# A change to a kernel

A Trainium2 kernel in Tile. Each change is traced through the code before it is run; then its result is given, and at the end why.

## The inputs

From the reference program:

~~~python
kernel_name = 'mk_gnn_ffn_d1_gnn_r8_6b59af'
~~~

The reference program's inputs, by name, type and shape:

~~~text
x: float32 [1250, 512]
src: int32 [20000]
dst: int32 [20000]
L0_gnn_Wq: float32 [512, 2048]
L0_gnn_bq: float32 [2048]
L0_gnn_Wk: float32 [512, 2048]
L0_gnn_bk: float32 [2048]
L0_gnn_Wv: float32 [512, 2048]
L0_gnn_bv: float32 [2048]
L0_gnn_Wskip: float32 [512, 2048]
L0_gnn_bskip: float32 [2048]
L0_gnn_Wlin: float32 [2048, 512]
L0_gnn_blin: float32 [512]
L0_gnn_gamma: float32 [512]
L0_gnn_beta: float32 [512]
L0_ffn_and_w1: float32 [160, 160]
L0_ffn_and_b1: float32 [160]
L0_ffn_and_w2: float32 [160, 160]
L0_ffn_and_b2: float32 [160]
L0_ffn_or_w1: float32 [160, 160]
L0_ffn_or_b1: float32 [160]
L0_ffn_or_w2: float32 [160, 160]
L0_ffn_or_b2: float32 [160]
L0_ffn_xor_w1: float32 [160, 160]
L0_ffn_xor_b1: float32 [160]
L0_ffn_xor_w2: float32 [160, 160]
L0_ffn_xor_b2: float32 [160]
~~~

## The kernel

This version passes the check below. Parts that the changes do not touch are left out, as marked.

~~~python
from contextlib import ExitStack
import concourse.bass as bass
import concourse.tile as tile
from concourse import mybir
from concourse._compat import with_exitstack
F = mybir.dt.float32
R = mybir.dt.float32r
H = mybir.dt.float16
B = mybir.dt.bfloat16
I = mybir.dt.int32
AF = mybir.ActivationFunctionType
OP = mybir.AluOpType
AX = mybir.AxisListType
N, D, NH, HC, E = 1250, 512, 4, 2048, 20000
KC = D // 128
TN = 125
NT = N // TN
GD = 8
EW = 128
NB = E // EW
NC, CN, CG = 4, 313, 44
NG = NC * CG
NQ = NG // 4
NS = NG * GD
NU = NS // 128
PAIRS = [(0,)] + [(t, t + 1) for t in range(1, NU, 2)]
EPS = 1e-5
BIG = 1e30
ROUND = float(1.5 * 2 ** 23)
def rows(ap, offset, pattern):
    return bass.AP(tensor=ap.tensor, offset=ap.offset + offset, ap=pattern)
@with_exitstack
def graph_ffn(ctx, tc, x, src, dst, WqT, WkT, WvT, WskT, Wlin, bias4, blin,
              gamma, beta, w1e, w2c, b2c, out):
    nc = tc.nc
    pe, act, dve, pool, sp = nc.tensor, nc.scalar, nc.vector, nc.gpsimd, nc.sync
    const = ctx.enter_context(tc.tile_pool(name="const", bufs=1))
    dram = ctx.enter_context(tc.tile_pool(name="dram", bufs=1, space=bass.MemoryType.DRAM))
    PS = bass.MemoryType.PSUM
    def copy_act(o, i, **k):
        act.activation(o, i, AF.Identity, **k)
    def mm3(o, lh, ll, rh, rl, first, last):
        pe.matmul(o, lh, rh, start=first, stop=False)
        pe.matmul(o, lh, rl, start=False, stop=False)
        pe.matmul(o, ll, rh, start=False, stop=last)
    table = dram.tile([N, 2 * D], H, name="table")
    dstp = dram.tile([NB + 2, EW], I, name="dstp")
    srcp = dram.tile([NB + 2, EW], I, name="srcp")
    pd = dram.tile([10, 128], F, name="pd")
    bnd = dram.tile([2, 256], F, name="bnd")
    reld = dram.tile([2, 128, EW], H, name="reld")
    idxT = const.tile([128, 256], I, name="idxT")
    jp = idxT[:, :128]
    pool.iota(jp, pattern=[[1, 128]], base=0, channel_multiplier=-1)
    identf = const.tile([128, 128], F, name="identf")
    dve.tensor_scalar(identf, jp, 0.0, None, op0=OP.is_equal)
    identh = const.tile([128, 128], H, name="identh")
    dve.tensor_scalar(identh, jp, 0.0, None, op0=OP.is_equal)
    pid = const.tile([128, 1], I, name="pid")
    pool.iota(pid, pattern=[[1, 1]], base=0, channel_multiplier=1)
    t8 = const.tile([128, 2], I, name="t8")
    dve.tensor_scalar(t8[:, 0:1], pid, 2, 7, op0=OP.logical_shift_right, op1=OP.bitwise_and)
    dve.tensor_scalar(t8[:, 1:2], pid, 3, None, op0=OP.bitwise_and)
    drow = const.tile([128, 1], F, name="drow")
    dve.tensor_copy(drow, t8[:, 0:1])
    hcol = const.tile([128, 1], F, name="hcol")
    dve.tensor_copy(hcol, t8[:, 1:2])
    h4 = const.tile([128, NH], F, name="h4")
    pool.iota(h4, pattern=[[1, NH]], base=0, channel_multiplier=0, allow_small_or_imprecise_dtypes=True)
    hmask = const.tile([128, NH], F, name="hmask")
    dve.tensor_scalar(hmask, h4, hcol, None, op0=OP.is_equal)
    s32 = const.tile([128, 4], I, name="s32")
    dve.tensor_scalar(s32[:, 0:1], pid, 31, None, op0=OP.bitwise_and)
    dve.tensor_scalar(s32[:, 1:2], pid, 5, None, op0=OP.logical_shift_right)
    s32f = const.tile([128, 2], F, name="s32f")
    dve.tensor_copy(s32f, s32[:, :2])
    selq = const.tile([128, 128], F, name="selq")
    pool.iota(selq, pattern=[[1, 32], [0, NH]], base=0, channel_multiplier=0, allow_small_or_imprecise_dtypes=True)
    dve.tensor_scalar(selq, selq, s32f[:, 0:1], None, op0=OP.is_equal)
    blk = const.tile([128, 4], F, name="blk")
    dve.tensor_scalar(blk, h4, s32f[:, 1:2], None, op0=OP.is_equal)
    zer = const.tile([128, 16], F, name="zer")
    dve.memset(zer, 0.0)
    g8 = const.tile([128, 2], F, name="g8")
    pool.iota(g8, pattern=[[128 * GD, 2]], base=0, channel_multiplier=GD, allow_small_or_imprecise_dtypes=True)
    d8 = const.tile([128, GD], F, name="d8")
    pool.iota(d8, pattern=[[1, GD]], base=0, channel_multiplier=0, allow_small_or_imprecise_dtypes=True)
    nthr = const.tile([128, 10], F, name="nthr")
    pool.iota(nthr, pattern=[[128, 10]], base=0, channel_multiplier=1, allow_small_or_imprecise_dtypes=True)
    w16 = const.tile([128, 4, 16], F, name="w16")
    pool.iota(w16, pattern=[[0, 4], [1, 16]], base=-16, channel_multiplier=0, allow_small_or_imprecise_dtypes=True)
    i16 = const.tile([128, 16], F, name="i16")
    pool.iota(i16, pattern=[[1, 16]], base=0, channel_multiplier=0, allow_small_or_imprecise_dtypes=True)
    gam = const.tile([128, D], F, name="gam")
    bet = const.tile([128, D], F, name="bet")
    w2b = const.tile([128, 480], F, name="w2b")
    b2b = const.tile([128, 2, 3], F, name="b2b")
    w18 = const.tile([18, 480], R, name="w18")
    bvW = const.tile([128, D], F, name="bvW")
    c0b = const.tile([128, D], F, name="c0b")
    slot = const.tile([128, 3, 16], F, name="slot")
    sloti = const.tile([128, 2, 16], I, name="sloti")
    seen = const.tile([1, 1], I, name="seen")
    sbT = const.tile([128, 4, NU], F, name="sbT")
    nrm = const.tile([128, NH, 2, 3], F, name="nrm")
    nrv = const.tile([128, 3, NH, 2], F, name="nrv")
    scA = const.tile([128, 2, NH], F, name="scA")
    scM = const.tile([128, 2, NH + 1], F, name="scM")
    scB = const.tile([128, 4, NH], F, name="scB")
    scR = const.tile([128, 3], F, name="scR")
    scO = const.tile([128, 2], F, name="scO")
    scZ = const.tile([128, NH], F, name="scZ")
    ubs = const.tile([128, KC, NH], F, name="ubs")
    bqk = const.tile([128, NH], F, name="bqk")
    XN = {c: const.tile([128, 2 * KC, 256], H, name=f"xn{c}") for c in range(2)}
    XV = {}
    m16 = ctx.enter_context(tc.tile_pool(name="m16", bufs=1, side="right"))
    mhi = m16.tile([128, KC, NH + 1, D], H, name="mhi")
    mlo = m16.tile([128, KC, NH + 1, D], H, name="mlo")
    a16p = ctx.enter_context(ExitStack())
    a16 = a16p.enter_context(tc.tile_pool(name="a16", bufs=1, side="right"))
    ahi = a16.tile([128, KC, NH, D], H, name="ahi")
    alo = a16.tile([128, KC, NH, D], H, name="alo")
    wb16 = a16.tile([128, KC, 2, NH], H, name="wb16")
    psp = ctx.enter_context(ExitStack())
    ps = psp.enter_context(tc.tile_pool(name="ps", bufs=1, space=PS))
    stg = ctx.enter_context(ExitStack())
    st = stg.enter_context(tc.tile_pool(name="st", bufs=4, side="left"))
    s1p = stg.enter_context(ExitStack())
    s1 = s1p.enter_context(tc.tile_pool(name="s1", bufs=1, side="left"))
    ones = st.tile([128, 128], F, name="ones", bufs=1)
    dve.memset(ones, 1.0)
    def bank(k, shape, dt=F):
        return ps.tile(shape, dt, name=f"b{k}" if k < 7 else "misc")
    squares = []
    def load_pair(w, r0, side, sq, bias=(), diag=None):
        raw = st.tile([128, 2, D], F, name="raw", bufs=3)
        sp.dma_start(raw, w[r0:r0 + 256, :].rearrange("(t p) d -> p t d", p=128))
        if diag is not None:
            for t in range(2):
                v = raw[:, t, (diag + t) * 128:(diag + t + 1) * 128]
                dve.tensor_add(v, v, identf)
        hi = st.tile([128, 2, D], R, name=side + "hi")
        lo = st.tile([128, 2, D], R, name=side + "lo")
        copy_act(hi, raw)
        (pool if w in (WskT,Wlin) else dve).tensor_sub(lo, raw, hi.bitcast(F))
        squares.append((raw, sq))
        for b in bias:
            bias_sum(b[0], raw, *b[1:])
        return hi, lo
    def square():
        while squares:
            raw, sq = squares.pop(0)
            jk = st.tile([128, 2 * D], B, name="jk", bufs=1)
            act.activation(jk, raw.rearrange("p t d -> p (t d)"), AF.Square, accum_out=sq)
    bqs = st.tile([128, NH, KC, 16], R, name="bqs", bufs=1)
    bks = st.tile([128, NH, KC, 16], R, name="bks", bufs=1)
    blr = st.tile([1, D], F, name="blr", bufs=1)
    pool.dma_start(blr, blin)
    brow = s1.tile([64, 128], F, name="pk")
    pool.dma_start(brow, bias4)
    last = s1.tile([1, NB], I, name="last")
    pool.dma_start(last, rows(dst, EW - 1, [[E, 1], [EW, NB]]))
    NPAD = (NB + 2) * EW - E
    pool.dma_start(dstp.rearrange("(o a) b -> o (a b)", o=1)[:, :E], dst.rearrange("(o a) -> o a", o=1))
    pool.dma_start(srcp.rearrange("(o a) b -> o (a b)", o=1)[:, :E], src.rearrange("(o a) -> o a", o=1))
    padi = s1.tile([1, 2, 2 * EW], I, name="cur")
    pool.memset(padi[:, 0], 2000)
    pool.memset(padi[:, 1], 0)
    for k, e in enumerate((dstp, srcp)):
        pool.dma_start(e.rearrange("(o a) b -> o (a b)", o=1)[:, E:], padi[:, k, :NPAD])
    pcol = bank(7, [128, 64])
    pe.transpose(pcol, brow, identf[:64, :64])
    colf = s1.tile([128, 4, NH, KC], F, name="colf")
    dve.tensor_copy(colf.rearrange("p a b c -> p (a b c)"), pcol)
    zb = s1.tile([128, NH * KC * 16], F, name="oth")
    dve.memset(zb, 0.0)
    for v, tl in ((0, bqs), (1, bks)):
        dve.tensor_copy(tl.rearrange("p a b c -> p (a b c)"), zb)
        for h in range(NH):
            r = 8 * v + 2 * h
            dve.tensor_copy(tl[:, h, :, r], colf[:, v, h, :])
            dve.tensor_sub(tl[:, h, :, r + 1], colf[:, v, h, :], tl.bitcast(F)[:, h, :, r])
    def bias_sum(acc, raw, v, h, c):
        for t in range(2):
            b = colf[:, v, h, c + t:c + t + 1]
            if h == c == t == 0:
                dve.tensor_scalar(acc, raw[:, t], b, None, op0=OP.mult)
            else:
                dve.scalar_tensor_tensor(acc, raw[:, t], b, acc, op0=OP.mult, op1=OP.add)
    bsq = s1.tile([128, 3, NH, KC], F, name="bsq")
    dve.tensor_mul(bsq[:, :2], colf[:, :2], colf[:, :2])
# ... lines 193 to 196 left out
    bqc = s1.tile([128, NH], F, name="bqc")
    dve.tensor_reduce(bqc, bsq[:, 2], axis=AX.X, op=OP.add)
    def bound(dst, k, a, b):
        t = s1.tile([128, 4], F, name="bnd", bufs=2)
        ti = t.bitcast(I)
        dve.tensor_mul(t[:, 0:1], a, b)
        dve.tensor_scalar(t[:, 0:1], t[:, 0:1], 1e-30, 1e30, op0=OP.max, op1=OP.min)
        dve.tensor_scalar(ti[:, 1:2], ti[:, 0:1], 23, None, op0=OP.logical_shift_right)
        dve.tensor_scalar(ti[:, 1:2], ti[:, 1:2], 129.0, None, op0=OP.add)
        di = dst.bitcast(I)
        dve.tensor_scalar(di[:, 1, k:k + 1], ti[:, 1:2], 1, 23, op0=OP.logical_shift_right,
                          op1=OP.logical_shift_left)
        dve.tensor_scalar(di[:, 0, k:k + 1], di[:, 1, k:k + 1], -1.0, float((254 + 15) << 23), op0=OP.mult,
                          op1=OP.add)
    def sums(src_, n, k=7):
        p = bank(k, [128, n])
        pe.matmul(p, ones, src_, start=True, stop=True)
        return p
    def newton(v, y, a):
        dve.tensor_scalar(y.bitcast(I), v.bitcast(I), 1, None, op0=OP.logical_shift_right)
        dve.tensor_scalar(y.bitcast(I), y.bitcast(I), -1.0, float(0x5F3759DF), op0=OP.mult, op1=OP.add)
        c = 1.0
        for _ in range(3):
            if v.shape[-1] == 1:
                dve.scalar_tensor_tensor(a, y, v, y, op0=OP.mult, op1=OP.mult)
            else:
                dve.tensor_mul(a, y, y)
                dve.tensor_mul(a, a, v)
            dve.scalar_tensor_tensor(y, a, 3.0 * c * c, y, op0=OP.subtract, op1=OP.mult)
            c *= -2.0 * c * c
        return 1.0 / c
    def norm_in():
        XS = {}
        def load(b):
            if b < NT // 2:
                XS[b] = s1.tile([TN, 2, D], F, name="xs", bufs=2)
                pool.dma_start(XS[b], x[2 * b * TN:2 * (b + 1) * TN, :].rearrange("(t p) d -> p t d", p=TN))
# ... lines 234 to 236 left out
        for b in range(NT // 2):
            mv = s1.tile([TN, 2, 2], F, name="mv", bufs=2)
            nr = s1.tile([TN, 3, 2], F, name="nr", bufs=2)
            xs = XS.pop(b)
            for k in range(2):
                bs = s1.tile([TN, 6], F, name="bs", bufs=2)
# ... lines 243 to 250 left out
            pk = s1.tile([TN, 2, 2, D], H, name="pk")
# ... lines 252 to 258 left out
    def plan():
        g16 = s1.tile([128, 128], F, name="g16")
        pool.iota(g16, pattern=[[1, 16], [0, GD]], base=0, channel_multiplier=0, allow_small_or_imprecise_dtypes=True)
        gq = s1.tile([128, 3], I, name="gq")
        dve.tensor_scalar(gq[:, 0:1], pid, 15, None, op0=OP.bitwise_and)
        dve.tensor_scalar(gq[:, 1:2], pid, 4, None, op0=OP.logical_shift_right)
        dve.tensor_scalar(gq[:, 2:3], pid, 7, None, op0=OP.bitwise_and)
        gf = s1.tile([128, 3], F, name="gf")
        dve.tensor_copy(gf, gq)
        dve.tensor_scalar(g16, g16, gf[:, 0:1], None, op0=OP.is_equal)
        gm = s1.tile([128, 8], F, name="gm")
        dve.tensor_scalar(gm, d8, gf[:, 1:2], None, op0=OP.is_equal)
        ck = s1.tile([NC * GD, 8], F, name="ck")
        cki = s1.tile([NC * GD, 2], I, name="cki")
        dve.tensor_scalar(cki[:, 0:1], pid[:NC * GD, :], 3, None, op0=OP.logical_shift_right)
        dve.tensor_scalar(cki[:, 1:2], pid[:NC * GD, :], 7, None, op0=OP.bitwise_and)
        dve.tensor_copy(ck[:, 0:2], cki)
        dve.tensor_scalar(ck[:, 2:3], ck[:, 0:1], float(-CN), float(N), op0=OP.mult, op1=OP.add)
        dve.tensor_scalar(ck[:, 2:3], ck[:, 2:3], float(CN), -1.0, op0=OP.min, op1=OP.add)
        dve.tensor_sub(ck[:, 2:3], ck[:, 2:3], ck[:, 1:2])
        dve.tensor_scalar(ck[:, 4:8], h4[:NC * GD, :], ck[:, 0:1], None, op0=OP.is_equal)
        cn = s1.tile([NC, 1], F, name="cn")
        dve.tensor_scalar(cn, pid[:NC, :], float(CN), None, op0=OP.mult)
        dm = s1.tile([128, GD], F, name="dm")
        dve.tensor_scalar(dm, d8, gf[:, 2:3], None, op0=OP.is_equal)
        lastf = s1.tile([1, NB], F, name="junk")
        dve.tensor_copy(lastf, last)
        pb = bank(6, [128, NB])
        pe.matmul(pb, ones[:1, :], lastf, start=True, stop=True)
        lb = s1.tile([128, NB], H, name="lb")
        copy_act(lb, pb)
        junk = s1.tile([128, NB], F, name="junk")
        yield
        def count(o, e, thr):
            w = e.shape[-1]
            dve.scalar_tensor_tensor(junk[:, :w], e, thr, one_w[:, :w], op0=OP.is_lt, op1=OP.mult, accum_out=o)
        one_w = s1.tile([128, NB], B, name="one_w")
        dve.memset(one_w, 1.0)
        pc = s1.tile([128, 2, 10], F, name="pc")
# ... lines 298 to 301 left out
        pi = s1.tile([128, 10], I, name="pi")
        dve.tensor_copy(pi, pc[:, 0])
        pw = s1.tile([128, 10, EW], I, name="wi")
        for t in range(10):
            pool.indirect_dma_start(out=pw[:, t, :], out_offset=None, in_=dstp,
                                    in_offset=bass.IndirectOffsetOnAxis(ap=pi[:, t:t + 1], axis=0))
        for _ in range(4):
            yield
        for t in range(10):
            count(pc[:, 1, t:t + 1], pw[:, t, :], nthr[:, t:t + 1])
            if t % 5 == 4:
                yield
        dve.scalar_tensor_tensor(pc[:, 1], pc[:, 0], float(EW), pc[:, 1], op0=OP.mult, op1=OP.add)
        sp.dma_start(pd.rearrange("t p -> p t"), pc[:, 1])
        w = CN + 1
        pn = s1.tile([NC * GD, 5, w], F, name="wi")
        io, nx = pn[:NC, 2], pn[:NC, 3]
        pool.dma_start(pn[:, 0, :], rows(pd, 0, [[CN, NC], [0, GD], [1, w]]))
        pool.dma_start(pn[:, 1, :], rows(pd, 1, [[CN, NC], [1, GD], [1, w]]))
        pool.iota(pn[:, 2, :], pattern=[[1, w]], base=0, channel_multiplier=0, allow_small_or_imprecise_dtypes=True)
        pool.tensor_scalar(pn[:, 4, :], pn[:, 2, :], ck[:, 2:3], 1e6, op0=OP.is_gt, op1=OP.mult)
        for _ in range(3):
            yield
        dve.tensor_add(pn[:, 1, :], pn[:, 1, :], pn[:, 4, :])
        dve.scalar_tensor_tensor(pn[:, 4, :], pn[:, 1, :], float(EW), pn[:, 0, :], op0=OP.subtract, op1=OP.is_le)
        pt = bank(6, [NC, w])
        pe.matmul(pt, ck[:, 4:8], pn[:, 4, :], start=True, stop=True)
        dve.tensor_add(nx, pt, io)
        yield
        for k in range(2):
            pool.dma_start(bnd[k].rearrange("(a b) -> a b", b=16), zer[:16, :16])
        cu = s1.tile([NC, CG + 1], F, name="cu")
        dve.memset(cu[:, 0:1], 0.0)
        for k in range(CG):
            a, b = min(k, CN), min(GD * k, CN) + 1
            dve.scalar_tensor_tensor(pn[:NC, 4, a:b], io[:, a:b], cu[:, k:k + 1], nx[:, a:b], op0=OP.is_equal,
                                     op1=OP.mult, accum_out=cu[:, k + 1:k + 2])
            if k % 4 == 3:
                yield
        bn = s1.tile([NC, 2, CG], F, name="bn")
        dve.tensor_sub(bn[:, 1, :], cu[:, 1:], cu[:, :CG])
        dve.tensor_scalar(bn[:, 0, :], cu[:, :CG], cn, None, op0=OP.add)
        for k in range(2):
            sp.dma_start(bnd[k, :NG].rearrange("(c s) -> c s", s=CG), bn[:, k, :])
        bc = s1.tile([128, 2, 2], F, name="bc")
        sp.dma_start(bc, rows(bnd, 0, [[1, 128], [256, 2], [128, 2]]))
        for _ in range(4):
            yield
        bi = s1.tile([128, 2], I, name="bi")
        dve.tensor_copy(bi, bc[:, 0, :])
        wp = s1.tile([128, 2], F, name="wp")
# ... lines 353 to 355 left out
        for _ in range(4):
            yield
        ci = s1.tile([128, 2], I, name="ci")
        dve.tensor_copy(ci, wp)
        wi = s1.tile([128, 2, 2, EW], I, name="wi")
# ... lines 361 to 364 left out
        for _ in range(4):
            yield
        rel = s1.tile([128, 2, EW], H, name="rel")
        for g in range(2):
            dve.tensor_scalar(rel[:, g, :], wi[:, g, 0, :], bc[:, 0, g:g + 1], None, op0=OP.subtract)
        sp.dma_start(reld.rearrange("g p e -> p g e"), rel)
        ge = s1.tile([128, 2, EW], H, name="ge")
        dve.tensor_scalar(ge, rel, 0.0, None, op0=OP.is_ge)
        cs = s1.tile([128, 2], F, name="cs")
# ... lines 374 to 377 left out
        fl = s1.tile([128, 1], F, name="fl")
        dve.tensor_reduce(fl, pt, axis=AX.X, op=OP.add)
        dve.tensor_scalar(fl, fl, float(E), None, op0=OP.is_equal)
        yield
        dve.tensor_copy(seen, fl[:1, :])
        dve.tensor_sub(bc[:, 0, :], bc[:, 0, :], g8)
        dve.scalar_tensor_tensor(bc[:, 0, :], bc[:, 0, :], fl, g8, op0=OP.mult, op1=OP.add)
        dve.tensor_scalar(bc[:, 1, :], bc[:, 1, :], float(GD), fl, op0=OP.subtract, op1=OP.mult)
        dve.tensor_scalar(bc[:, 1, :], bc[:, 1, :], float(GD), None, op0=OP.add)
        v8 = s1.tile([128, GD], F, name="v8", bufs=2)
        sl = s1.tile([128, 2, 2, GD], F, name="sl")
        for g in range(2):
            dve.tensor_scalar(sl[:, g, 0], d8, bc[:, 0, g:g + 1], None, op0=OP.add)
            dve.tensor_scalar(sl[:, g, 1], sl[:, g, 0], float(N), None, op0=OP.is_lt)
            dve.scalar_tensor_tensor(v8, d8, bc[:, 1, g:g + 1], sl[:, g, 1], op0=OP.is_lt, op1=OP.mult)
            dve.tensor_mul(sl[:, g, 0], sl[:, g, 0], v8)
# ... lines 394 to 396 left out
        def to_slots(v, n, k0):
            mv = s1.tile([128, 2, n, 8, GD], F, name=f"mv{n}")
            for g in range(2):
                dve.tensor_tensor(mv[:, g], v[:, g, :, None, :].to_broadcast([128, n, 8, GD]),
                                  gm[:, None, :, None].to_broadcast([128, n, 8, GD]), op=OP.mult)
            p = bank(6, [128, 2, n, 8, GD])
            for g in range(2):
                pe.matmul(p[:, g].rearrange("p k t d -> p (k t d)"), g16, mv[:, g].rearrange("p k t d -> p (k t d)"),
                          start=True, stop=True)
            for g in range(2):
                dve.tensor_tensor(mv[:, g], p[:, g], dm[:, None, None, :].to_broadcast([128, n, 8, GD]), op=OP.mult)
                dve.tensor_reduce(slot[:, k0:k0 + n, 8 * g:8 * g + 8], mv[:, g], axis=AX.X, op=OP.add)
# ... lines 409 to 411 left out
        srch = s1.tile([128, 2, EW], H, name="srch")
        copy_act(srch, wi[:, :, 1, :])
        pt = bank(6, [128, 2, 128], H)
        for g in range(2):
            pe.transpose(pt[:, g, :], srch[:, g, :], identh)
        copy_act(idxT, pt.rearrange("p a b -> p (a b)"))
        yield
        ct = s1.tile([128, 2, 1, GD], F, name="ct")
        for g in range(2):
            for d in range(GD):
                dve.scalar_tensor_tensor(junk[:, :EW], rel[:, g, :], float(d), one_w[:, :EW], op0=OP.is_equal,
                                         op1=OP.mult, accum_out=ct[:, g, 0, d:d + 1])
            yield
# ... lines 425 to 427 left out
    def ffn_weights():
        w1r = s1.tile([18, 480], F, name="pk")
# ... lines 430 to 440 left out
        hi = s1.tile([18, 480], R, name="xs", bufs=2)
        dve.tensor_copy(hi, w1r)
        lo = s1.tile([18, 480], F, name="xs", bufs=2)
        dve.tensor_sub(lo, w1r, hi.bitcast(F))
        pm = s1.tile([18, 3], F, name="pm")
# ... lines 446 to 454 left out
    def scales_a(pub):
        rw = st.tile([16, D], F, name="raw", bufs=3)
        copy_act(rw, pub)
        pt = bank(7, [128, KC, 16])
        for i in range(KC):
            pe.transpose(pt[:, i, :], rw[:, i * 128:(i + 1) * 128], identf[:16, :16])
        b = s1.tile([128, 2, KC, NH], F, name="bcol")
        for k in range(2):
            dve.tensor_reduce(b[:, k], pt[:, :, 8 * k:8 * k + 8].rearrange("p i (h l) -> p i h l", l=2), axis=AX.X, op=OP.add)
        for k, c in enumerate((2.0 ** -5, 2.0 ** -3, 8.0)):
            dve.tensor_scalar(scB[:, k], scA[:, 0], c, None, op0=OP.mult)
        dve.tensor_scalar(scB[:, 3], scA[:, 1], 2.0 ** -18 / float(D) ** 0.5, None, op0=OP.mult)
        def each(k):
            return scB[:, None, k].to_broadcast([128, KC, NH])
        dve.tensor_mul(ubs, b[:, 0], each(0))
        dve.tensor_mul(b[:, 1], b[:, 1], each(1))
        dve.tensor_copy(wb16[:, :, 0, :], b[:, 1])
        dve.tensor_sub(wb16[:, :, 1, :], b[:, 1], wb16[:, :, 0, :])
        t = s1.tile([128, NH], F, name="hm")
# ... lines 474 to 478 left out
    def chain(*gs):
        for g in gs:
            yield from g
    plan_work = chain(plan())
    norm_work = chain(norm_in(), ffn_weights())
    def advance(g, n=1):
        for _ in range(n):
            next(g, None)
    def evac(hi, lo, p, s):
        copy_act(hi, p, scale=s)
        dve.scalar_tensor_tensor(lo, p, s, hi, op0=OP.mult, op1=OP.subtract)
    LP, MV, MW, MS = {}, {}, {}, {}
    def load_a(u):
        h, c2 = divmod(u, 2)
        r0 = h * D + c2 * 256
        LP[u] = (load_pair(WqT, r0, "L", nrm[:, h, 0, c2:c2 + 1]), load_pair(WkT, r0, "R", nrm[:, h, 1, c2:c2 + 1]))
    def load_first():
        raw = [st.tile([128, 2, D], F, name="raw", bufs=3) for _ in range(2)]
        pr = [[st.tile([128, 2, D], R, name=side + k) for k in ("hi", "lo")] for side in "LR"]
        for t in range(2):
            for r, (hi, lo), w in zip(raw, pr, (WqT, WkT)):
                sp.dma_start(r[:, t], w[128 * t:128 * t + 128, :])
                copy_act(hi[:, t], r[:, t])
                dve.tensor_sub(lo[:, t], r[:, t], hi[:, t].bitcast(F))
        for k in range(2):
            squares.append((raw[k], nrm[:, 0, k, 0:1]))
        LP[0] = pr
    def load_v(h, c2):
        r0 = h * D + c2 * 256
        MV[h, c2] = load_pair(WvT, r0, "L", nrv[:, 0, h, c2:c2 + 1])
        MW[h, c2] = load_pair(Wlin, r0, "R", nrv[:, 1, h, c2:c2 + 1],
                              [(bvW, 2, h, 2 * c2), (c0b, 3, h, 2 * c2)], 2 * c2 if h == 0 else None)
    def load_s(h, c2):
        MS[h, c2] = load_pair(WskT, h * D + c2 * 256, "L", nrv[:, 2, h, c2:c2 + 1])
    load_first()
    load_a(1)
    square()
    pub = bank(5, [16, D])
    nb = 0
    for h in range(NH):
        pa = [bank((nb + i) % 5, [128, D]) for i in range(KC)]
        nb += KC
        for c2 in range(2):
            u = 2 * h + c2
            if u + 2 < 2 * NH:
                load_a(u + 2)
            else:
                load_v(0, u + 2 - 2 * NH)
            if u >= 2 * NH - 2:
                square()
            (qh, ql), (kh, kl) = LP.pop(u)
            for c in range(2):
                cc = 2 * c2 + c
                f, e = (h == 0 and cc == 0), (h == NH - 1 and cc == KC - 1)
                if cc == KC - 1:
                  with tc.high_priority(offset=150):
                    p = sums(nrm[:, h].rearrange("p a b -> p (a b)"), 6)
                    n2 = s1.tile([128, 2], F, name="n2", bufs=2)
                    dve.tensor_reduce(n2, p.rearrange("p (a b) -> p a b", b=3), axis=AX.X, op=OP.add)
                    bound(scA, h, n2[:, 0:1], n2[:, 1:2])
                for i in range(KC):
                    s = slice(i * 128, (i + 1) * 128)
                    mm3(pa[i], qh[:, c, s], ql[:, c, s], kh[:, c], kl[:, c], cc == 0, cc == KC - 1)
                pe.matmul(pub, bqs[:, h, cc, :], kh[:, c], start=f, stop=False)
                pe.matmul(pub, bqs[:, h, cc, :], kl[:, c], start=False, stop=False)
                pe.matmul(pub, bks[:, h, cc, :], qh[:, c], start=False, stop=False)
                pe.matmul(pub, bks[:, h, cc, :], ql[:, c], start=False, stop=e)
                if cc == KC - 1:
                  with tc.high_priority(offset=150):
                    for i in range(KC):
                        evac(ahi[:, i, h, :], alo[:, i, h, :], pa[i], scA[:, 0, h:h + 1])
                if c == 1:
                    square()
# ... lines 552 to 554 left out
    scales_a(pub)
    psk = [bank(2 + i, [128, D]) for i in range(KC)]
    nb = 0
    for h in range(NH):
        pairs = [MV.pop((h, k)) for k in range(2)], [MW.pop((h, k)) for k in range(2)]
        V = [(a[:, c], b[:, c]) for a, b in pairs[0] for c in range(2)]
        W = [(a[:, c], b[:, c]) for a, b in pairs[1] for c in range(2)]
        for i in range(KC):
            if i % 2 == 0:
                load_s(h, i // 2)
            if i == 3:
                square()
            s = slice(i * 128, (i + 1) * 128)
            if i == 0:
              with tc.high_priority(offset=150):
                pn = bank(nb % 2, [128, 2, 2])
                nb += 1
                for k in range(2):
                    pe.matmul(pn[:, k], ones, nrv[:, k, h, :], start=True, stop=True)
                n2 = s1.tile([128, 2], F, name="n2", bufs=2)
                dve.tensor_reduce(n2, pn, axis=AX.X, op=OP.add)
                bound(scM, h, n2[:, 0:1], n2[:, 1:2])
            p = bank(nb % 2, [128, D])
            nb += 1
            for c in range(KC):
                mm3(p, V[c][0][:, s], V[c][1][:, s], W[c][0], W[c][1], c == 0, c == KC - 1)
            with tc.high_priority(offset=150):
                evac(mhi[:, i, h, :], mlo[:, i, h, :], p, scM[:, 0, h:h + 1])
            advance(norm_work)
            advance(plan_work, 4)
        for c2 in range(2):
            if h + 1 < NH:
# ... lines 587 to 589 left out
            for c in range(2):
                cc = 2 * c2 + c
                f, e = (h == 0 and cc == 0), (h == NH - 1 and cc == KC - 1)
                for i in range(KC):
                    s = slice(i * 128, (i + 1) * 128)
                    mm3(psk[i], sh[:, c, s], sl[:, c, s], W[cc][0], W[cc][1], f, e)
                advance(plan_work, 4)
    advance(norm_work, 1000)
    advance(plan_work, 1000)
    pn = bank(nb % 2, [128, 2, 2 * NH])
    nb += 1
    for k in range(2):
        pe.matmul(pn[:, k], ones, nrv[:, 1 + k].rearrange("p h b -> p (h b)"), start=True, stop=True)
    n2 = s1.tile([128, 2], F, name="n2", bufs=2)
    dve.tensor_reduce(n2, pn, axis=AX.X, op=OP.add)
    bound(scM, NH, n2[:, 0:1], n2[:, 1:2])
    bm = s1.tile([128, 4], F, name="bm")
    dve.tensor_reduce(bm[:, 0:1], scM[:, 1], axis=AX.X, op=OP.max)
    dve.tensor_reduce(bm[:, 1:2], scM[:, 0], axis=AX.X, op=OP.min)
    dve.tensor_copy(scO[:, 0:1], bm[:, 1:2])
    dve.tensor_scalar(scO[:, 1:2], bm[:, 0:1], 2.0 ** -23, None, op0=OP.mult)
    zz = s1.tile([128, NH], F, name="hm")
# ... lines 612 to 617 left out
    def load_xn(T, xg):
        pool.indirect_dma_start(out=xg, out_offset=None, in_=table,
                                in_offset=bass.IndirectOffsetOnAxis(ap=sloti[:, 0, T:T + 1], axis=0))
        sp.dma_start_transpose(XV[T], xg)
    def views(c):
        for k, T in enumerate(PAIRS[c]):
            XV[T] = XN[c][:, :, 128 * k:128 * k + 128]
    for c in range(2):
        xg = st.tile([128, 2, 2 * D], H, name="raw", bufs=3)
# ... lines 627 to 629 left out
    for i in range(KC):
        evac(mhi[:, i, NH, :], mlo[:, i, NH, :], psk[i], scO[:, 0:1])
    pool.tensor_add(c0b[:1], c0b[:1], blr)
    for k, o in enumerate((bvW, c0b)):
        p = bank(6 + k, [128, D])
        pe.matmul(p, ones, o, start=True, stop=True)
        copy_act(o, p)
    stg.close()
    gp = ExitStack()
    gs = gp.enter_context(tc.tile_pool(name="gs", bufs=2, side="left"))
    UT, X, XT, SP_, MK, PP, RDN, PT, ZS, ZT, FP = ({} for _ in range(11))
    def qbk(nt, xv):
        p = bank(7, [128, 2, 8])
        for k in range(nt):
            n = slice(128 * k, 128 * k + 128)
            for i in range(KC):
                pe.matmul(p[:, k, :NH], xv[:, KC + i, n], wb16[:, i, 0, :], start=(i == 0), stop=False,
                          skip_group_check=True)
            for i in range(KC):
                pe.matmul(p[:, k, :], xv[:, i, n], wb16[:, i].rearrange("p a b -> p (a b)"),
                          start=False, stop=(i == KC - 1), skip_group_check=True)
        sb = gs.tile([128, 2, 2, NH], F, name="sb", bufs=1)
        copy_act(sb[:, :nt].rearrange("p k a h -> p k (a h)"), p[:, :nt], scale=0.25)
        dve.tensor_add(sb[:, :nt, 0], sb[:, :nt, 0], sb[:, :nt, 1])
        dve.tensor_add(sb[:, :nt, 0], sb[:, :nt, 0], bqk[:, None, :].to_broadcast([128, nt, NH]))
        return sb[:, :nt, 0]
    def u_block(j, h, nt, xv, ut, nb):
        nn = 128 * nt
        p = bank(nb % 2, [128, 256])
        js = slice(j * 128, (j + 1) * 128)
        for i in range(KC):
            mm3(p[:, :nn], ahi[:, i, h, js], alo[:, i, h, js], xv[:, i, :nn], xv[:, KC + i, :nn], i == 0, i == KC - 1)
        tm = gs.tile([128, 256], F, name="tm")
        tv, pv = (a[:, :nn].rearrange("p (t n) -> p t n", n=128) for a in (tm, p))
        kw = dict(scale=2.0 ** -13, bias=ubs[:, j, h:h + 1])
        copy_act(tv, pv, **kw)
        copy_act(ut[:, :nt, j, 0, :, h], pv, **kw)
        dve.tensor_sub(ut[:, :nt, j, 1, :, h], tv, ut[:, :nt, j, 0, :, h])
    def u_work(c):
        t0, nt = PAIRS[c][0], len(PAIRS[c])
        ut = gs.tile([128, 2, KC, 2, 128, NH], H, name="ut")
        for k in range(nt):
            UT[t0 + k] = ut[:, k]
        xv = XN[c]
        for j in range(KC):
            for h in range(NH):
                u_block(j, h, nt, xv, ut, j * NH + h)
                if (j, h) == (1, 0):
                    sb1 = qbk(nt, xv)
                    sbk = gs.tile([128, 4, 2, NH], F, name="sbk", bufs=1)
                    for k in range(nt):
                        dve.tensor_tensor(sbk[:, :, k], sb1[:, None, k].to_broadcast([128, 4, NH]),
                                          blk[:, :, None].to_broadcast([128, 4, NH]), op=OP.mult)
                    p = bank(7, [128, 4, 2, NH])
                    for k in range(nt):
                        pe.matmul(p[:, :, k], selq, sbk[:, :, k], start=True, stop=True)
                    for k in range(nt):
                        dve.tensor_mul(sbk[:, :, k], p[:, :, k], hmask[:, None, :].to_broadcast([128, 4, NH]))
                    dve.tensor_reduce(sbT[:, :, t0:t0 + nt], sbk[:, :, :nt], axis=AX.X, op=OP.add)
                yield
    def gather(q):
        for k in range(4):
            g = 4 * q + k
            X[g] = gs.tile([128, 2 * D], H, name="xe", bufs=12)
            pool.indirect_dma_start(out=X[g], out_offset=None, in_=table,
                                    in_offset=bass.IndirectOffsetOnAxis(ap=idxT[:, g:g + 1], axis=0))
    def xpose(q):
        for k in range(4):
            g = 4 * q + k
            XT[g] = gs.tile([128, 2 * KC, 128], H, name="xt", bufs=8)
            sp.dma_start_transpose(XT[g], X[g])
    def masks(q):
        mk = gs.tile([128, 4, EW], B, name="mk")
        mr = mk.bitcast(H)
        for k in range(4):
            sp.dma_start(mr[:, k, :], rows(reld, 4 * (q + k) * EW, [[EW, 4], [0, 32], [1, EW]]))
        dve.tensor_scalar(mk, mr, drow, -BIG, op0=OP.not_equal, op1=OP.mult)
        for k in range(4):
            MK[q + k] = mk[:, k, :]
    def scores(q):
        p = bank(2 + q % 2, [128, 3, EW])
        SP_[q] = p
        xv = [XT[4 * q + k].rearrange("p (l c) e -> p c l e", l=2) for k in range(4)]
        t, ql = divmod(q, 4)
        def u(k, j, l):
            return UT[t][:, j, l, 32 * ql + GD * k:32 * ql + GD * k + GD, :].rearrange("p n h -> p (n h)")
        def both(j, stop):
            for k in range(4):
                pe.matmul(p[32 * k:32 * k + 32, :2, :], u(k, j, 0), xv[k][:, j], start=(j == 0), stop=stop,
                          skip_group_check=True)
        def high(j):
            for k in range(4):
                pe.matmul(p[32 * k:32 * k + 32, 0, :], u(k, j, 1), xv[k][:, j, 0, :], start=False,
                          stop=False, skip_group_check=True)
        for j in range(KC):
            if j < KC - 1:
                both(j, False)
                high(j)
            else:
                high(j)
                both(j, True)
    def softmax(q):
        p = SP_[q]
        t1 = gs.tile([128, EW], F, name="t1", bufs=1)
        dve.scalar_tensor_tensor(t1, p[:, 0, :], sbT[:, q % 4, q // 4:q // 4 + 1], MK.pop(q), op0=OP.add, op1=OP.add)
        c = gs.tile([128, 4], F, name="c4", bufs=4)
# ... lines 736 to 738 left out
        PP[q] = gs.tile([128, EW], F, name="pp")
# ... lines 740 to 743 left out
    def ptrans(q):
        p = SP_.pop(q)[:, 2, :]
        pe.transpose(p, PP.pop(q), identf)
        th = gs.tile([128, 128], H, name="th")
        tl = gs.tile([128, 128], H, name="tl")
        copy_act(th, p, scale=4096.0)
        dve.scalar_tensor_tensor(tl, p, 4096.0, th, op0=OP.mult, op1=OP.subtract)
        PT[q] = (th, tl)
    def zsum(q):
        th, tl = PT.pop(q)
        p = bank(4, [128, D])
        xv = [X.pop(4 * q + k) for k in range(4)]
        for s, (w, l) in enumerate(((th, 0), (th, 1), (tl, 0))):
            for k in range(4):
                pe.matmul(p[32 * k:32 * k + 32], w[:, 32 * k:32 * k + 32], xv[k][:, D * l:D * l + D],
                          start=(s == 0), stop=(s == 2), skip_group_check=True)
        ZS[q] = gs.tile([128, D], F, name="zs")
        copy_act(ZS[q], p, scale=RDN.pop(q))
    def ztrans(q):
        p = bank(5, [128, KC, 128])
        zs = ZS.pop(q)
        for i in range(KC):
            pe.transpose(p[:, i, :], zs[:, i * 128:(i + 1) * 128], identf)
        t, ql = divmod(q, 4)
        if ql == 0:
            ZT[t] = (gs.tile([128, KC, 4, 128], H, name="zh"), gs.tile([128, KC, 4, 128], H, name="zl"))
        zh, zl = ZT[t]
        copy_act(zh[:, :, ql, :], p)
        dve.tensor_sub(zl[:, :, ql, :], p, zh[:, :, ql, :])
    def tail_mm(t):
        p = bank(0 if t == NU - 1 else 6, [128, D])
        wide = None
        if t in (NU - 2, NU - 1):
            if t == NU - 2:
                FP["end"] = gs.tile([128, 2, 3, D], F, name="ut")
# ... lines 779 to 782 left out
        for h in (NH, *range(NH)):
            for i in range(KC):
                if h < NH:
                    lh, ll = zh[:, i, :, h], zl[:, i, :, h]
                else:
                    lh, ll = XV[t][:, i], XV[t][:, KC + i]
                mm3(p, lh, ll, mhi[:, i, h, :], mlo[:, i, h, :], k == 0, k == 5 * KC - 1)
                k += 1
                yield
        rests.append(tail_rest(t, p, wide))
    def norm_col(hx):
        bs = gs.tile([128, 6], F, name="bs2")
        mv = gs.tile([128, 4], F, name="mv2")
        dve.bn_stats(bs, hx)
        dve.bn_aggr(mv[:, :2], bs)
        dve.tensor_scalar(mv[:, 1:2], mv[:, 1:2], EPS, None, op0=OP.add)
        return mv[:, 0:1], mv[:, 2:3], newton(mv[:, 1:2], mv[:, 2:3], mv[:, 3:4])
    def first_part(t, wide):
        if wide is None:
            xt, ha, xd = (gs.tile([128, D], F, name=n, bufs=1) for n in ("xin", "ha", "xd"))
        else:
            xt, ha, xd = (wide[:, k, :] for k in range(3))
        pool.indirect_dma_start(out=xt, out_offset=None, in_=x,
                                in_offset=bass.IndirectOffsetOnAxis(ap=sloti[:, 0, t:t + 1], axis=0))
        dve.scalar_tensor_tensor(ha, bvW, slot[:, 2, t:t + 1], c0b, op0=OP.mult, op1=OP.add)
        pool.tensor_add(xt, xt, bet)
        FP[t] = xt, ha, xd
    def tail_rest(t, p, wide):
# ... lines 811 to 815 left out
        mu, rs, _ = norm_col(ha)
# ... lines 817 to 825 left out
        bt = gs.tile([128, 4, 16], F, name="bt", bufs=1)
        dve.scalar_tensor_tensor(bt, xd[:, 16:80].rearrange("p (a b) -> p a b", b=16), 0.5, w16, op0=OP.is_gt,
                                 op1=OP.mult)
        fi = gs.tile([128, 4, 4], F, name="fi")
        dve.tensor_reduce(fi[:, 0, :], bt, axis=AX.X, op=OP.min)
        dve.tensor_scalar(fi[:, 1, :], fi[:, 0, :], 0.0, 16.0, op0=OP.is_lt, op1=OP.mult)
        in6 = gs.tile([128, 2, 6], F, name="in6")
# ... lines 833 to 837 left out
        inp = gs.tile([128, 2, 3, 6], R, name="inp")
        dve.tensor_copy(inp[:, :, 0:2, :], in6[:, :, None, :].to_broadcast([128, 2, 2, 6]))
        dve.tensor_sub(inp[:, :, 2, :], in6, inp.bitcast(F)[:, :, 0, :])
        yield
        pi = bank(7, [18, 2, 128])
        inf = inp.bitcast(F).rearrange("p r a b -> p r (a b)")
        for r in range(2):
            pe.transpose(pi[:, r, :], inf[:, r, :], identf)
        inT = gs.tile([18, 2, 128], R, name="inT", bufs=1)
        copy_act(inT, pi)
        yield
        y = gs.tile([128, 2, 3], F, name="y")
        scr = gs.tile([128, 160], F, name="scr", bufs=1)
        for r in range(2):
            pf = bank(7 if t < NU - 1 or r else 1, [128, 480])
            pe.matmul(pf, inT[:, r, :], w18, start=True, stop=True)
            for o in range(3):
# ... lines 855 to 858 left out
        w = gs.tile([128, 8], F, name="w8")
# ... lines 860 to 867 left out
        rs_ = gs.tile([128, 2], F, name="res")
# ... lines 869 to 872 left out
        oh = gs.tile([128, 2, 16], F, name="oh")
# ... lines 874 to 881 left out
    def step(q):
        while q:
            try:
                next(q[0])
                return
            except StopIteration:
                q.pop(0)
    def fill(k, r=0):
        for _ in range(k):
            step(tails)
        for _ in range(r):
            step(rests)
    XN[2] = gs.tile([128, 2 * KC, 256], H, name="xn2", bufs=1)
    def load_pair_xn(c):
        if c > 2:
            XN[c] = XN[c - 3]
        views(c)
        for T in PAIRS[c]:
            load_xn(T, gs.tile([128, 2 * D], H, name="xe", bufs=12))
# ... lines 901 to 945 left out
    with tc.If(found == 0):
        with ExitStack() as fb:
            gs = fb.enter_context(tc.tile_pool(name="fs", bufs=1, side="left"))
            CW = (NB + 2) * EW // 128
            ei = gs.tile([128, 2, CW], I, name="ei")
            for k, e in enumerate((dstp, srcp)):
                sp.dma_start(ei[:, k, :], e.rearrange("a b -> (a b)").rearrange("(p c) -> p c", p=128))
            ef = gs.tile([128, 2, CW], F, name="ef")
            dve.tensor_copy(ef, ei)
            io = gs.tile([128, 1280], F, name="io")
            pool.iota(io, pattern=[[1, 1280]], base=0, channel_multiplier=0, allow_small_or_imprecise_dtypes=True)
            xa = gs.tile([TN, NT, 2 * D], H, name="xa")
# ... lines 958 to 960 left out
            xf = gs.tile([128, 2 * KC, 1280], H, name="xf")
            for t in range(10):
                xg = gs.tile([128, 2 * D], H, name="xg")
# ... lines 964 to 966 left out
            for t in range((N + 127) // 128):
                XV[t] = xf[:, :, t * 128:(t + 1) * 128]
                sbn = qbk(1, xf[:, :, t * 128:(t + 1) * 128])
                ut = gs.tile([128, 1, KC, 2, 128, NH], H, name="ut")
# ... lines 971 to 975 left out
                for c in range(CW):
                    os = gs.tile([128, N], B, name="os", bufs=2)
                    dve.tensor_scalar(os, io[:, :N], ef[:, 1, c:c + 1], None, op0=OP.is_equal)
                    od = gs.tile([128, 128], B, name="od", bufs=2)
# ... lines 980 to 982 left out
                cn = gs.tile([128, N], F, name="cn")
                for k, (a, w) in enumerate(cols):
                    copy_act(cn[:, a:a + w], pn[k][:, :w])
                mk = gs.tile([128, N], F, name="mk")
# ... lines 987 to 989 left out
                zh = gs.tile([128, KC, 4, 128], H, name="zh")
                zl = gs.tile([128, KC, 4, 128], H, name="zl")
                ZT[t] = (zh, zl)
                for h in range(NH):
                    s_ = gs.tile([128, N], F, name="s_")
# ... lines 995 to 1001 left out
                    c = gs.tile([128, 4], F, name="c4")
# ... lines 1003 to 1012 left out
                    for k in range(NT):
                        p = bank(7, [TN, 128])
                        pe.transpose(p, s_[:, k * TN:(k + 1) * TN], identf)
                        th = gs.tile([TN, 128], H, name="th", bufs=2)
                        tl = gs.tile([TN, 128], H, name="tl", bufs=2)
# ... lines 1018 to 1020 left out
                    zs = gs.tile([128, D], F, name="zs")
# ... lines 1022 to 1031 left out
_OUTS = [((N, D), 'float32')]
def kernel(**inputs):
# ... lines 1034 to 1054 left out
    for name, a in feeds.items():
        a = _np.ascontiguousarray(a)
        arrays[f"in_{name}_dram"] = a
        args.append(nc.dram_tensor(f"in_{name}_dram", a.shape, _mybir.dt.from_np(a.dtype), kind="ExternalInput").ap())
    for i, (shape, dtype) in enumerate(_OUTS):
        args.append(nc.dram_tensor(f"out_{i}_dram", shape, _mybir.dt.from_np(_np.dtype(dtype)), kind="ExternalOutput").ap())
# ... lines 1061 to 1065 left out
~~~

## The check

Each version is built for the chip and then run in the instruction-level simulator with its race detector on. The run must end, and the outputs must be finite and agree with the reference within bounds. A version can fail by a data race, a semaphore race, a deadlock, NaN or inf, wrong values, a read of memory that it has not written, or a refusal by the build. The simulator fills memory that was never written with NaN and refuses most reads of bytes that still belong to an earlier tile. Tile gives a tile its slot at its first write; tiles of one tag take their slots in the order in which the code first writes them, while other ready work may be reordered; a deadlock over slots is found when the kernel is built.

## Change 1, to the kernel above

~~~diff
--- before.py
+++ after.py
@@ -49,6 +49,16 @@
     pd = dram.tile([10, 128], F, name="pd")
     bnd = dram.tile([2, 256], F, name="bnd")
     reld = dram.tile([2, 128, EW], H, name="reld")
+    psp = ctx.enter_context(ExitStack())
+    ps = psp.enter_context(tc.tile_pool(name="ps", bufs=1, space=PS))
+    m16 = ctx.enter_context(tc.tile_pool(name="m16", bufs=1, side="right"))
+    mhi = m16.tile([128, KC, NH + 1, D], H, name="mhi")
+    mlo = m16.tile([128, KC, NH + 1, D], H, name="mlo")
+    warm = mlo[:, 0, 0, :]
+    dve.memset(warm, 0.0)
+    pw = ps.tile([128, D], F, name="b6")
+    for k in range(8):
+        pe.matmul(pw, warm[:, :128], warm, start=True, stop=True)
     idxT = const.tile([128, 256], I, name="idxT")
     jp = idxT[:, :128]
     pool.iota(jp, pattern=[[1, 128]], base=0, channel_multiplier=-1)
@@ -114,16 +124,11 @@
     bqk = const.tile([128, NH], F, name="bqk")
     XN = {c: const.tile([128, 2 * KC, 256], H, name=f"xn{c}") for c in range(2)}
     XV = {}
-    m16 = ctx.enter_context(tc.tile_pool(name="m16", bufs=1, side="right"))
-    mhi = m16.tile([128, KC, NH + 1, D], H, name="mhi")
-    mlo = m16.tile([128, KC, NH + 1, D], H, name="mlo")
     a16p = ctx.enter_context(ExitStack())
     a16 = a16p.enter_context(tc.tile_pool(name="a16", bufs=1, side="right"))
     ahi = a16.tile([128, KC, NH, D], H, name="ahi")
     alo = a16.tile([128, KC, NH, D], H, name="alo")
     wb16 = a16.tile([128, KC, 2, NH], H, name="wb16")
-    psp = ctx.enter_context(ExitStack())
-    ps = psp.enter_context(tc.tile_pool(name="ps", bufs=1, space=PS))
     stg = ctx.enter_context(ExitStack())
     st = stg.enter_context(tc.tile_pool(name="st", bufs=4, side="left"))
     s1p = stg.enter_context(ExitStack())
@@ -133,8 +138,15 @@
     def bank(k, shape, dt=F):
         return ps.tile(shape, dt, name=f"b{k}" if k < 7 else "misc")
     squares = []
+    nraw = [0]
+    def raw_tile():
+        nraw[0] += 1
+        k = nraw[0] % 5
+        if k < 2:
+            return XN[k].bitcast(F).rearrange("p a (b c) -> p (a b) c", c=128).rearrange("p (t k) c -> p t (k c)", t=2)
+        return st.tile([128, 2, D], F, name="raw", bufs=3)
     def load_pair(w, r0, side, sq, bias=(), diag=None):
-        raw = st.tile([128, 2, D], F, name="raw", bufs=3)
+        raw = raw_tile()
         sp.dma_start(raw, w[r0:r0 + 256, :].rearrange("(t p) d -> p t d", p=128))
         if diag is not None:
             for t in range(2):
@@ -213,8 +225,7 @@
         pe.matmul(p, ones, src_, start=True, stop=True)
         return p
     def newton(v, y, a):
-        dve.tensor_scalar(y.bitcast(I), v.bitcast(I), 1, None, op0=OP.logical_shift_right)
-        dve.tensor_scalar(y.bitcast(I), y.bitcast(I), -1.0, float(0x5F3759DF), op0=OP.mult, op1=OP.add)
+        dve.tensor_scalar(y.bitcast(I), v.bitcast(I), -0.5, float(0x5F3759DF), op0=OP.mult, op1=OP.add)
         c = 1.0
         for _ in range(3):
             if v.shape[-1] == 1:
@@ -493,7 +504,7 @@
         r0 = h * D + c2 * 256
         LP[u] = (load_pair(WqT, r0, "L", nrm[:, h, 0, c2:c2 + 1]), load_pair(WkT, r0, "R", nrm[:, h, 1, c2:c2 + 1]))
     def load_first():
-        raw = [st.tile([128, 2, D], F, name="raw", bufs=3) for _ in range(2)]
+        raw = [raw_tile() for _ in range(2)]
         pr = [[st.tile([128, 2, D], R, name=side + k) for k in ("hi", "lo")] for side in "LR"]
         for t in range(2):
             for r, (hi, lo), w in zip(raw, pr, (WqT, WkT)):
@@ -516,7 +527,7 @@
     pub = bank(5, [16, D])
     nb = 0
     for h in range(NH):
-        pa = [bank((nb + i) % 5, [128, D]) for i in range(KC)]
+        pa = [bank((0, 1, 2, 3, 4, 7)[(nb + i) % 6], [128, D]) for i in range(KC)]
         nb += KC
         for c2 in range(2):
             u = 2 * h + c2
@@ -697,7 +708,13 @@
         for k in range(4):
             g = 4 * q + k
             XT[g] = gs.tile([128, 2 * KC, 128], H, name="xt", bufs=8)
-            sp.dma_start_transpose(XT[g], X[g])
+            if q >= 40 and k == 3:
+                p = bank(g % 2, [128, 2 * KC, 128], H)
+                for i in range(2 * KC):
+                    pe.transpose(p[:, i], X[g][:, 128 * i:128 * i + 128], identh)
+                dve.tensor_copy(XT[g], p)
+            else:
+                sp.dma_start_transpose(XT[g], X[g])
     def masks(q):
         mk = gs.tile([128, 4, EW], B, name="mk")
         mr = mk.bitcast(H)
~~~

### Trace

1. The diff, hunk by hunk.
 - Hunk 1: opens `ps` and `m16` earlier, adds a `memset` of `mlo[:, 0, 0, :]`, and adds eight fp16 matmuls into a new `b6` PSUM tile.
 - Hunk 2: removes the old openings of `m16` and `ps`.
 - Hunk 3: `raw_tile()` cycles five staging buffers: const tiles `XN[0]`, `XN[1]` viewed as fp32, and the three slots of tag `raw`.
 - Hunk 4: `newton` makes its seed in one DVE instruction.
 - Hunk 5: `load_first` uses `raw_tile()`.
 - Hunk 6: `pa` rotates over banks 0-4 and 7 (tag `misc`).
 - Hunk 7: for `q >= 40 and k == 3`, `xpose` uses eight PE transposes in bank `g % 2` and a DVE copy into `XT[g]`.

2. Warm-up operands. `dve.memset(warm, 0.0)` writes 512 fp16 per partition, which is all that `warm[:, :128]` and `warm` read. The output [128, 512] fp32 is 2048 B, exactly one bank. Each matmul has `start=True, stop=True`, so nothing accumulates. Does the later `evac(mhi[:, 0, 0, :], mlo[:, 0, 0, :], ...)` race with the PE reads? Both go through the same `mlo` tile, so the write after read is tracked and gets a wait. `pw` is never read; the next `bank(6, ...)` is the `sums(..., 6)` of head 0 and waits for its release. The `pw` inside `plan` is a local name.

3. Pool order. Do const tiles created after `m16` opens collide with it? `const` takes the default side, `m16` is `side="right"`, and `a16` still opens after `m16` on the right. A pool that grows below a later one already occurs: `ones = st.tile(...)` comes after `s1` opens. The set of PSUM tags stays b0..b6 and misc, eight banks. No SBUF tile is added, so the sum does not move.

4. Shape of the `XN` view. `XN[k]` is [128, 8, 256] fp16, 4096 B per partition. As fp32 it is [128, 8, 128]. With c=128, b=1, giving [128, 8, 128]; then t=2, k=4 gives [128, 2, 512], with k step 128 over a contiguous c, which merges. It matches the raw tile's 4096 B. `square()` flattens t (step 512) and d (step 1), also mergeable. `raw[:, t, ...]` with `diag` and `r[:, t]` in `load_first` are plain slices. A bitcast that changes element size has no printed precedent; nothing printed forbids it.

5. Deferred squares on a reused const buffer. A slot tile is protected by its own later readers, even ones traced late. `XN` is one tile, so a `square()` traced after the buffer's next load would read the new data. Is the square of load n always traced before load n+5?
 - Start: loads 1 (k=1, XN1), 2, 3, 4 (`raw`), then `square()` empties the list.
 - u=0: loads 5 (XN0) and 6 (XN1), square at c == 1. Load 6 reuses XN1 after load 1's square was traced.
 - u=3, a middle trip: two loads, then a square. u=6 and u=7: `load_v` makes two loads and `square()` follows directly.
 - Second phase, head h: one `load_s` at i=0, one at i=2, square at i=3: at most two pending.
 - Then `load_v(h+1, c2)`, two loads for each c2. Its surroundings (587-589) are left out.

6. Does that omission matter? The next head at i == 0 runs `pe.matmul(pn[:, k], ones, nrv[:, k, h, :], ...)`, and `nrv[:, 0]` and `nrv[:, 1]` for that head are filled only by the squares of `load_v`. The printed lines between that matmul and the prior i == 3 square hold none, so the passing version must trace squares in the unseen part, at the latest after c2=1. At most four loads are then pending, below five. Last head: the i == 3 square takes both `load_s`, and no load follows. The list is empty before `load_xn`. `bias_sum` reads raw inside `load_pair` itself, in time.

7. Later use of `XN`. `load_xn` writes `XN[c][:, :, 128k:128k+128]` by DMA transpose, after every staging reader in code; the same tile orders them. Does weight data leak? `PAIRS[0]` is (0,), so columns 128..255 of `XN[0]` keep staging bytes. `u_block` reads `xv[:, i, :nn]` with nn=128 and `qbk` reads k=0 only. `PAIRS[1]` = (1, 2) fills both halves. No leak.

8. Slots of `raw`. `rw` and the two `xg` tiles still use the tag; weights now take three of every five loads from it. The additional waits on `XN` point only to earlier-traced instructions. No cycle is found.

9. `newton`. Formerly seed = C - (v >> 1), done in fp32 after the shift. Now it is v * -0.5 + C. The Trainium skill's page on VectorE says that integer operands are converted to fp32 and are exact only below 2^24. For v near 1.0 the bits are 1065353216, the product is -532676608, and the sum is about 1.065e9 and positive. Rounding is of the order of 64 units out of 2^23 mantissa steps, a relative change near 1e-5 in a seed that is off by up to some 3 %. Three Newton passes absorb it. No bitwise operation is mixed with arithmetic, and an int32 view with float immediates was already used on the removed line.

10. `pa` banks. nb=0: 0,1,2,3. nb=4: 4,7,0,1. nb=8: 2,3,4,7. nb=12: 0,1,2,3. The four are distinct within each head, and none is 5 (`pub`) or 6 (`sums`). Bank 7 users printed nearby: `pcol` before, `scales_a`'s `pt` after; inside the head loop `sums` passes 6. Could head 1 on bank 7 hold something that it needs itself? Nothing in the loop takes `misc` besides `pa`. `psk` takes 2..5 after head 3 evacuates 2 and 3; the copy `rw` frees 5. A 2048 B tile fits the bank.

11. `xpose`, first and last cases. NG=176, NQ=44, so q=40..43 and g=163,167,171,175, all odd: always bank 1. `p` is 8*128*2 = 2048 B, one bank. Input fp16, output fp16, identity `identh`: same types as the existing `pt` of `srch`. Each `p[:, i]` is 256 B, contiguous, 4-byte aligned, of even length, so paired half-word writes land correctly. DVE reads PSUM fp16 and writes SBUF fp16, both legal.

12. Is the layout the same? Column block i of `X[g]` becomes `XT[g][:, i, :]`, feature 128i+p on partition p. `scores` splits it `(l c)`, with l=1 the low half; `u_block` uses `xv[:, i]` against `ahi[:, i]`, whose rows are 128i+p, and KC+i as low. The DMA form must give this same order, so the values agree.

13. Bank 1 and the `xt` slots. `p` holds bank 1 until the copy obtains an `xt` slot, freed by `scores(q-2)`. Could `u_block`, alternating banks 0 and 1, be stuck behind it? t=10 is the last tile, in pair (9, 10); that `u_work` must be traced before `scores(36)`. A cycle would need `xpose(40)` traced before the last `u_block`, over four groups ahead, while `xe` has 12 slots, three groups. The driver lines are left out, but such a lead is unlikely. The `pf` on bank 1 at t == NU-1 comes after scores(43). `tail_mm(10)` holds bank 0 across yields, not 1. `X[g]` lives until `zsum`, so the PE read is covered.

14. Weighing. No certain fault was found. The riskiest new access is the staging of raw weights in `XN` with deferred squares. It is closed by `pe.matmul(pn[:, k], ones, nrv[:, k, h, :], ...)`, which forces the squares before a fifth load, and by `if i == 3: square()`. Residual risks are the size-changing bitcast and slot pressure around bank 1 at the unseen driver. The forecast is that the version passes.

Verdict before the run: it passes the check (chance of passing: 85 in 100).

### Result

The version deadlocked.

~~~text
DeadlockException: Deadlock detected!
Tile misc_656 (needed by I-657, InstMatmult from kernel.py::225) is waiting for a slot of tag 'misc' (without tag= or offset=, a tile's tag is its name) of pool 'ps' (bufs=1); all of that tag's slots are held by misc_512.
Tile b4_715 (needed by I-735, InstMatmult from kernel.py::43) is waiting for a slot of tag 'b4' (without tag= or offset=, a tile's tag is its name) of pool 'ps' (bufs=1); all of that tag's slots are held by b4_511.
Tile Lhi_972 (needed by I-974, InstActivation from kernel.py::41) is waiting for a slot of tag 'Lhi' (without tag= or offset=, a tile's tag is its name) of pool 'st' (bufs=4); all of that tag's slots are held by Lhi_517, Lhi_619, Lhi_719, Lhi_850.
Tile Rhi_980 (needed by I-982, InstActivation from kernel.py::41) is waiting for a slot of tag 'Rhi' (without tag= or offset=, a tile's tag is its name) of pool 'st' (bufs=4); all of that tag's slots are held by Rhi_522, Rhi_625, Rhi_725, Rhi_855.
Tile b0_966 (needed by I-992, InstMatmult from kernel.py::43) is waiting for a slot of tag 'b0' (without tag= or offset=, a tile's tag is its name) of pool 'ps' (bufs=1); all of that tag's slots are held by b0_513.
Tile b1_967 (needed by I-995, InstMatmult from kernel.py::43) is waiting for a slot of tag 'b1' (without tag= or offset=, a tile's tag is its name) of pool 'ps' (bufs=1); all of that tag's slots are held by b1_514.
Tile b2_968 (needed by I-998, InstMatmult from kernel.py::43) is waiting for a slot of tag 'b2' (without tag= or offset=, a tile's tag is its name) of pool 'ps' (bufs=1); all of that tag's slots are held by b2_713.
Tile b3_969 (needed by I-1001, InstMatmult from kernel.py::43) is waiting for a slot of tag 'b3' (without tag= or offset=, a tile's tag is its name) of pool 'ps' (bufs=1); all of that tag's slots are held by b3_714.
[cut]
~~~

## Trying a fix

`misc_656` waits for `misc_512`; its matmul, I-657 at line 225, is the one in `sums`. The printed call there passes 6, so this call, likely in a left-out line reached during head 1, takes the default `k=7`, tag `misc`. Tiles 511 to 514 are `b4`, `misc`, `b0`, `b1`: head 1's `pa` at nb=4, chosen by the new `% 6` line. They are released only by that head's `evac`, which needs `scA` from `bound`. Likely the scale tiles of the unseen call precede those of `bound` in tag order, which closes the cycle. `b4_715` and the `Lhi`, `Rhi`, `b0` to `b3` waits follow behind it; the message is cut. One repair is to keep `misc` free inside a head. Bank 5 is `pub` and 6 is `sums`, so only banks 0 to 4 can rotate.

~~~diff
--- before.py
+++ after.py
@@ -528,5 +528,5 @@
     nb = 0
     for h in range(NH):
-        pa = [bank((0, 1, 2, 3, 4, 7)[(nb + i) % 6], [128, D]) for i in range(KC)]
+        pa = [bank((nb + i) % 5, [128, D]) for i in range(KC)]
         nb += KC
         for c2 in range(2):
~~~

With `pa` on banks 0 to 4, the `sums` call on `misc` no longer waits for an accumulator of its own head, and the bank order of this loop is that of the passing kernel. The warm-up, the `XN` staging, the `newton` seed and the PE transposes stay. The patch adds no tile. What remains is a fault that the deadlock hid, above all bank 1 in `xpose` against driver lines left out, or values from the staged weights; both look sound. Chance of passing: 82 in 100.

The patched version passed the check.

The run confirms that taking bank 7 out of the `pa` rotation cures the deadlock; it was not made on a chip. The patch takes hunk 6 back and so gives up the sixth accumulator bank; the run tests no kept hunk alone. The cause guessed at left-out lines. "The printed call there passes 6" is false of the bank: that 6 is `n`. So is "6 is `sums`": no printed line of the loop that fills `pa` takes bank 6, which could be tried for `pa`.

## Why change 1 failed

The second argument of `sums(nrm[:, h].rearrange("p a b -> p (a b)"), 6)` is `n`, the column count (2*3 = 6). `def sums(src_, n, k=7)` leaves `k` at 7, and `bank` names k = 7 `"misc"`. The call is the head's own norm sum, so no left-out line is needed to explain the wait.

With head 1's `pa[1]` in the only `misc` slot, that sum has to wait for `evac(ahi[:, i, h, :], alo[:, i, h, :], pa[i], scA[:, 0, h:h + 1])`. The scale there comes from `bound(scA, h, ...)`, which reads the result of the same sum. The cycle does not depend on scheduling or on the order of scale tiles. The deciding rule, one holder per tag at `bufs=1`, comes from the message and the code.

Before the change `(nb + i) % 5` never yielded 7, so `misc` stayed free for `sums`. The patch restores that.

On a chip. The build stops while the instructions are being ordered, so no program exists and nothing reaches a chip.

The trace in hindsight. Step 10 went wrong: "`sums` passes 6" and "Nothing in the loop takes `misc` besides `pa`". The 6 was assumed to be a bank without binding it to the signature of `sums`, where `p = bank(k, [128, n])` puts it in the shape. The trace's own row "nb=4: 4,7,0,1", set beside the scale that `evac` takes, would then have shown the cycle before the run.

Step 2 misreads it too: the next `bank(6, ...)` in the printed code is `pb` in `plan`, not the head's `sums`. Step 14's "No certain fault was found" fell with it.

The accesses ranked risky in step 14, the staging in `XN` with its size-changing bitcast and the bank 1 transposes, are untouched by the patch and stand in the patched version, which passed.

To carry over. When accumulators are rotated onto another single-slot PSUM tag, bind every helper call's arguments to its signature, defaults included, to list who else takes that tag. Then check whether releasing the accumulator needs a result that must first take the same slot.
